# Input staging of the first layer's normalisation: tile reuse, buffer counts and load bookkeeping in stage A

A Trainium2 kernel in Tile, reviewed for correctness before it was run.

## The reference

~~~python
import numpy as np
import jax
import jax.numpy as jnp
def _softmax(x, axis=-1):
    return jax.nn.softmax(x, axis=axis)
def _gelu(x):
    return jax.nn.gelu(x, approximate=True)
def _silu(x):
    return jax.nn.silu(x)
def _sigmoid(x):
    return jax.nn.sigmoid(x)
def _layernorm(x, axis=-1, eps=1e-5):
    m = jnp.mean(x, axis=axis, keepdims=True)
    v = jnp.var(x, axis=axis, keepdims=True)
    return (x - m) / jnp.sqrt(v + eps)
def _scatter_add(tgt, idx, src, axis=0):
    return tgt.at[idx].add(src)
def _segment_sum(src, seg, n):
    return jax.ops.segment_sum(src, seg, n)
kernel_name = 'mk_adj_preln_d2_adj_256_47933f'
def setup_inputs(seed: int = 0):
    np.random.seed(seed)
    _w = jnp.asarray
    def _rec_inputs():
        import jax
        import jax.numpy as jnp
        _gk = jax.random.key(seed)
        x = 7.22e-05 + 1 * jax.random.normal(jax.random.fold_in(_gk, 1), (128, 128, 256), jnp.float32)
        _a = jax.random.bernoulli(jax.random.fold_in(_gk, 2), 0.125, (128, 128, 128))
        _a = jnp.logical_or(_a, jnp.swapaxes(_a, -1, -2))
        _a = jnp.logical_or(_a, jnp.eye(128, dtype=bool))
        _af = _a.astype(jnp.float32)
        adj = _af
        return x, adj
    x, adj = _rec_inputs()
    def _L0_gnn_setup():
        import jax, jax.numpy as jnp
        import numpy as np
        from jax import lax
        DIM = 256
        EPS = 1e-05
        def _bn(h, g, b, m, v):
            scale = g / jnp.sqrt(v + EPS)
            return h * scale[None, :, None] + (b - m * scale)[None, :, None]
        def _conv1d(h, w, pad):
            return lax.conv_general_dilated(h, w, window_strides=(1,), padding=[(pad, pad)], dimension_numbers=('NCH', 'OIH', 'NCH'))
        key = jax.random.key(seed)
        ks = jax.random.split(key, 16)
        bs, n, d = (16, 2048, DIM)
        s = 0.05
        return {'x': jax.random.normal(ks[0], (bs, n, d), jnp.float32), 'mask': jnp.ones((bs, n, n), jnp.float32), 'w_se': jax.random.normal(ks[1], (3, d), jnp.float32) * s, 'b_se': jnp.zeros((3,), jnp.float32), 'conv1_w': jax.random.normal(ks[2], (d, d, 1), jnp.float32) * s, 'bn1_g': jnp.ones((d,), jnp.float32), 'bn1_b': jnp.zeros((d,), jnp.float32), 'bn1_m': jnp.zeros((d,), jnp.float32), 'bn1_v': jnp.ones((d,), jnp.float32), 'conv2_w': jax.random.normal(ks[3], (d, d, 17), jnp.float32) * s, 'bn2_g': jnp.ones((d,), jnp.float32), 'bn2_b': jnp.zeros((d,), jnp.float32), 'bn2_m': jnp.zeros((d,), jnp.float32), 'bn2_v': jnp.ones((d,), jnp.float32), 'w_msg': jax.random.normal(ks[4], (d, d), jnp.float32) * s, 'b_msg': jnp.zeros((d,), jnp.float32), 'w_ih': jax.random.normal(ks[5], (3 * d, 2 * d), jnp.float32) * s, 'b_ih': jnp.zeros((3 * d,), jnp.float32), 'w_hh': jax.random.normal(ks[6], (3 * d, d), jnp.float32) * s, 'b_hh': jnp.zeros((3 * d,), jnp.float32)}
    _L0_gnn_all = _L0_gnn_setup()
    _L0_gnn_in = {k: v for k, v in _L0_gnn_all.items() if k in ('w_se', 'b_se', 'conv1_w', 'bn1_g', 'bn1_b', 'bn1_m', 'bn1_v', 'conv2_w', 'bn2_g', 'bn2_b', 'bn2_m', 'bn2_v', 'w_msg', 'b_msg', 'w_ih', 'b_ih', 'w_hh', 'b_hh', )}
    del _L0_gnn_all
    def _L1_gnn_setup():
        import jax, jax.numpy as jnp
        import numpy as np
        GROUPS = [list(range(25)), [0, 1, 2, 3, 4, 5, 6, 7, 8], [0, 9, 10, 11, 12, 13, 14], [6, 7, 8, 12, 13, 14], [3, 4, 5, 9, 10, 11]]
        B, N, D_IN, D_HID = (8192, 25, 256, 512)
        def _graph_conv(x, adj, W, b):
            n = adj.shape[-1]
            A = adj + jnp.eye(n, dtype=adj.dtype)
            deg = jnp.sum(A, axis=-1)
            deg_safe = jnp.where(deg == 0, 1.0, deg)
            dinv = jnp.where(deg == 0, 0.0, deg_safe ** (-0.5))
            norm_adj = dinv[:, :, None] * A * dinv[:, None, :]
            support = jnp.einsum('bnd,de->bne', x, W)
            out = jnp.einsum('bnm,bme->bne', norm_adj, support) + b
            return jax.nn.relu(out)
        key = jax.random.key(seed)
        ks = jax.random.split(key, 7)
        s1 = float(np.sqrt(6.0 / (D_IN + D_HID)))
        s2 = float(np.sqrt(6.0 / (D_HID + D_IN)))
        return {'x': jax.random.normal(ks[0], (B, N, D_IN), dtype=jnp.float32), 'adj': jax.random.uniform(ks[1], (B, N, N), dtype=jnp.float32), 'W1': jax.random.uniform(ks[2], (5, D_IN, D_HID), jnp.float32, -s1, s1), 'b1': jnp.zeros((5, D_HID), dtype=jnp.float32), 'W2': jax.random.uniform(ks[3], (5, D_HID, D_IN), jnp.float32, -s2, s2), 'b2': jnp.zeros((5, D_IN), dtype=jnp.float32), 'fusion_w': jnp.ones((5,), dtype=jnp.float32)}
    _L1_gnn_all = _L1_gnn_setup()
    _L1_gnn_in = {k: v for k, v in _L1_gnn_all.items() if k in ('W1', 'b1', 'W2', 'b2', 'fusion_w', )}
    del _L1_gnn_all
    return {
        "x": x,
        "adj": adj,
        "L0_gnn_w_se": _L0_gnn_in["w_se"],
        "L0_gnn_b_se": _L0_gnn_in["b_se"],
        "L0_gnn_conv1_w": _L0_gnn_in["conv1_w"],
        "L0_gnn_bn1_g": _L0_gnn_in["bn1_g"],
        "L0_gnn_bn1_b": _L0_gnn_in["bn1_b"],
        "L0_gnn_bn1_m": _L0_gnn_in["bn1_m"],
        "L0_gnn_bn1_v": _L0_gnn_in["bn1_v"],
        "L0_gnn_conv2_w": _L0_gnn_in["conv2_w"],
        "L0_gnn_bn2_g": _L0_gnn_in["bn2_g"],
        "L0_gnn_bn2_b": _L0_gnn_in["bn2_b"],
        "L0_gnn_bn2_m": _L0_gnn_in["bn2_m"],
        "L0_gnn_bn2_v": _L0_gnn_in["bn2_v"],
        "L0_gnn_w_msg": _L0_gnn_in["w_msg"],
        "L0_gnn_b_msg": _L0_gnn_in["b_msg"],
        "L0_gnn_w_ih": _L0_gnn_in["w_ih"],
        "L0_gnn_b_ih": _L0_gnn_in["b_ih"],
        "L0_gnn_w_hh": _L0_gnn_in["w_hh"],
        "L0_gnn_b_hh": _L0_gnn_in["b_hh"],
        "L1_gnn_W1": _L1_gnn_in["W1"],
        "L1_gnn_b1": _L1_gnn_in["b1"],
        "L1_gnn_W2": _L1_gnn_in["W2"],
        "L1_gnn_b2": _L1_gnn_in["b2"],
        "L1_gnn_fusion_w": _L1_gnn_in["fusion_w"],
    }
def reference(x, adj, L0_gnn_w_se, L0_gnn_b_se, L0_gnn_conv1_w, L0_gnn_bn1_g, L0_gnn_bn1_b, L0_gnn_bn1_m, L0_gnn_bn1_v, L0_gnn_conv2_w, L0_gnn_bn2_g, L0_gnn_bn2_b, L0_gnn_bn2_m, L0_gnn_bn2_v, L0_gnn_w_msg, L0_gnn_b_msg, L0_gnn_w_ih, L0_gnn_b_ih, L0_gnn_w_hh, L0_gnn_b_hh, L1_gnn_W1, L1_gnn_b1, L1_gnn_W2, L1_gnn_b2, L1_gnn_fusion_w):
    import jax
    import jax.numpy as jnp
    def _L0_gnn_ref(x, mask, w_se, b_se, conv1_w, bn1_g, bn1_b, bn1_m, bn1_v, conv2_w, bn2_g, bn2_b, bn2_m, bn2_v, w_msg, b_msg, w_ih, b_ih, w_hh, b_hh):
        import jax, jax.numpy as jnp
        import numpy as np
        from jax import lax
        DIM = 256
        EPS = 1e-05
        def _bn(h, g, b, m, v):
            scale = g / jnp.sqrt(v + EPS)
            return h * scale[None, :, None] + (b - m * scale)[None, :, None]
        def _conv1d(h, w, pad):
            return lax.conv_general_dilated(h, w, window_strides=(1,), padding=[(pad, pad)], dimension_numbers=('NCH', 'OIH', 'NCH'))
        d = x.shape[-1]
        xc = jnp.transpose(x, (0, 2, 1))
        h = _bn(_conv1d(xc, conv1_w, 0), bn1_g, bn1_b, bn1_m, bn1_v)
        h = jax.nn.relu(h)
        h = _bn(_conv1d(h, conv2_w, 8), bn2_g, bn2_b, bn2_m, bn2_v)
        x_conv = jnp.transpose(jax.nn.relu(h + xc), (0, 2, 1))
        s = x @ w_se.T + b_se
        sq = jnp.sum(s * s, axis=-1)
        dist = sq[:, :, None] + sq[:, None, :] - 2.0 * jnp.einsum('bnd,bmd->bnm', s, s)
        A = jnp.exp(-dist) * mask
        msg = jax.nn.relu(x @ w_msg.T + b_msg)
        x_nmp = jnp.einsum('bnm,bmd->bnd', A, msg)
        x_in = jnp.concatenate([x_conv, x_nmp], axis=-1)
        gi = x_in @ w_ih.T + b_ih
        gh = x @ w_hh.T + b_hh
        gi_r, gi_z, gi_n = (gi[..., :d], gi[..., d:2 * d], gi[..., 2 * d:])
        gh_r, gh_z, gh_n = (gh[..., :d], gh[..., d:2 * d], gh[..., 2 * d:])
        r = jax.nn.sigmoid(gi_r + gh_r)
        z = jax.nn.sigmoid(gi_z + gh_z)
        nn_ = jnp.tanh(gi_n + r * gh_n)
        return (1.0 - z) * nn_ + z * x
    def _L1_gnn_ref(x, adj, W1, b1, W2, b2, fusion_w):
        import jax, jax.numpy as jnp
        import numpy as np
        GROUPS = [list(range(25)), [0, 1, 2, 3, 4, 5, 6, 7, 8], [0, 9, 10, 11, 12, 13, 14], [6, 7, 8, 12, 13, 14], [3, 4, 5, 9, 10, 11]]
        B, N, D_IN, D_HID = (8192, 25, 256, 512)
        def _graph_conv(x, adj, W, b):
            n = adj.shape[-1]
            A = adj + jnp.eye(n, dtype=adj.dtype)
            deg = jnp.sum(A, axis=-1)
            deg_safe = jnp.where(deg == 0, 1.0, deg)
            dinv = jnp.where(deg == 0, 0.0, deg_safe ** (-0.5))
            norm_adj = dinv[:, :, None] * A * dinv[:, None, :]
            support = jnp.einsum('bnd,de->bne', x, W)
            out = jnp.einsum('bnm,bme->bne', norm_adj, support) + b
            return jax.nn.relu(out)
        norm_w = jax.nn.softmax(fusion_w)
        fused = jnp.zeros_like(x)
        for g, idx_list in enumerate(GROUPS):
            idx = jnp.asarray(idx_list)
            x_g = x[:, idx, :]
            adj_g = adj[:, idx][:, :, idx]
            h = _graph_conv(x_g, adj_g, W1[g], b1[g])
            out_g = _graph_conv(h, adj_g, W2[g], b2[g])
            fused = fused.at[:, idx, :].add(norm_w[g] * out_g)
        return fused
    h = jnp.maximum(_layernorm(x, axis=-1), 0.0)
    x = x + _L0_gnn_ref(h, adj, L0_gnn_w_se, L0_gnn_b_se, L0_gnn_conv1_w, L0_gnn_bn1_g, L0_gnn_bn1_b, L0_gnn_bn1_m, L0_gnn_bn1_v, L0_gnn_conv2_w, L0_gnn_bn2_g, L0_gnn_bn2_b, L0_gnn_bn2_m, L0_gnn_bn2_v, L0_gnn_w_msg, L0_gnn_b_msg, L0_gnn_w_ih, L0_gnn_b_ih, L0_gnn_w_hh, L0_gnn_b_hh)
    h = jnp.maximum(_layernorm(x, axis=-1), 0.0)
    x = x + _L1_gnn_ref(h, adj, L1_gnn_W1, L1_gnn_b1, L1_gnn_W2, L1_gnn_b2, L1_gnn_fusion_w)
    return x
~~~

## The kernel before

This version deadlocked:

~~~text
DeadlockException: Deadlock detected!
Tile ws1_6_592 (needed by I-595, InstActivation from kernel.py::335) is waiting for a slot of tag 'ws' of pool 'tw' (bufs=2); all of that tag's slots are held by ws1_4_564, ws1_5_578.
Tile pw1_6_2_599 (needed by I-600, InstMatmult from kernel.py::328) is waiting for a slot of tag 'acc' of pool 'pacc' (bufs=4); all of that tag's slots are held by pw1_4_3_574, pw1_5_3_588, pw1_6_0_593, pw1_6_1_596.
Tile xn3_546 (needed by I-560, InstTensorScalarPtr from kernel.py::250) is waiting for a slot of tag 'xn' of pool 'ab' (bufs=1); all of that tag's slots are held by xn2_523.
Tile xa5_792 (needed by I-793, InstDMACopy from kernel.py::259) is waiting for a slot of tag 'xa' of pool 'ab' (bufs=2); all of that tag's slots are held by xa3_518, xa4_541.
If the tiles on a line above must be live at the same time, raise bufs= for their tag or give some of them another tag.
  line 793, in kernel: with tile.TileContext(nc) as tc:
~~~

~~~python
from contextlib import ExitStack
import numpy as np
import concourse.bass as bass
import concourse.tile as tile
from concourse import mybir
from concourse._compat import with_exitstack
FP = mybir.dt.float32
AF = mybir.ActivationFunctionType
ALU = mybir.AluOpType
PSUM = bass.MemoryType.PSUM
DRAM = bass.MemoryType.DRAM
B, N, D = 128, 128, 256
TAPS, PAD = 17, 8
HID = 512
EPS = 1e-5
P = 128
GB = 4
NQ = B // GB
F = 48
OB = F - TAPS + 1
NB = N // OB
BG = P // NB
BQ = BG // GB
NBAT = B // BG
NF = F // 2 - 1
NSLOT = 72
HB = NB // 2 * F
SB = 16
QS = SB // GB
NBLK = B // SB
GROUPS = [list(range(25)), list(range(9)), [0, 9, 10, 11, 12, 13, 14],
          [6, 7, 8, 12, 13, 14], [3, 4, 5, 9, 10, 11]]
NG = len(GROUPS)
SIZES = [len(g) for g in GROUPS]
OFFS = [sum(SIZES[:i]) for i in range(NG)]
NR = sum(SIZES)
NN = 25
RP = 64
WIDE = 32
def _runs():
    out = []
    for g, nodes in enumerate(GROUPS):
        i = 0
        while i < len(nodes):
            j = i
            while j + 1 < len(nodes) and nodes[j + 1] == nodes[j] + 1:
                j += 1
            out.append((OFFS[g] + i, nodes[i], j - i + 1))
            i = j + 1
    return out
def _fourier():
    fwd = np.zeros((P, F, NB))
    inv = np.zeros((P, OB * NB // 2))
    tap = np.zeros((TAPS, NSLOT))
    i, t = np.arange(OB), np.arange(TAPS)
    for b in range(NB):
        for u in range(F):
            n = OB * b + u - PAD
            if 0 <= n < N:
                fwd[n, 0, b], fwd[n, 1, b] = 1, (-1) ** u
                for f in range(1, NF + 1):
                    th = 2 * np.pi * ((f * u) % F) / F
                    fwd[n, 2 * f, b], fwd[n, 2 * f + 1, b] = np.cos(th), -np.sin(th)
    for b in range(NB // 2):
        s = slice(b * OB, (b + 1) * OB)
        inv[b * F, s], inv[b * F + 1, s] = 1 / F, (-1.0) ** i / F
        for f in range(1, NF + 1):
            th = 2 * np.pi * ((f * i) % F) / F
            inv[b * F + 2 * f, s] = 2 / F * np.cos(th)
            inv[b * F + 2 * f + 1, s] = -2 / F * np.sin(th)
    tap[:, 0], tap[:, 1] = 1, (-1.0) ** t
    for f in range(1, NF + 1):
        th = 2 * np.pi * ((f * t) % F) / F
        vr, vi = np.cos(th), np.sin(th)
        tap[:, 3 * f - 1], tap[:, 3 * f], tap[:, 3 * f + 1] = vr, -(vr + vi), vi - vr
    tap4 = np.zeros((P, NSLOT))
    for r in range(4):
        tap4[32 * r:32 * r + TAPS] = tap
    return fwd.reshape(P, F * NB), inv, tap4
def _constants():
    row_node = [n for g in GROUPS for n in g]
    row_group = [i for i, g in enumerate(GROUPS) for _ in g]
    fwd, inv, tap = _fourier()
    parts = {
        "ident": np.eye(P),
        "ones2": np.kron(np.eye(2), np.ones((RP, RP))),
        "et": np.zeros((P, 2 * RP)),
        "same": np.zeros((P, RP)),
        "diag": np.zeros((P, RP)),
        "e4": np.zeros((P, P)),
        "s2": np.zeros((P, 2 * WIDE)),
        "grp": np.zeros((P, NG)),
        "sgrp": np.zeros((P, 2 * NG)),
        "grpt": np.zeros((P, P)),
        "mhalf": np.full((P, 8), -0.5),
        "fwd": fwd, "inv": inv, "tap": tap,
        "sel": np.zeros((P, P)),
        "emb": np.zeros((P, 12)),
    }
    roles = {0: [(2, 2, 0), (0, 0, 1), (1, 1, 0), (0, 0, 1)],
             1: [(0, 0, -1), (0, 0, 1), (1, 1, 0), (1, 1, 0)],
             2: [(1, 1, 0), (1, 1, 0), (0, 0, -1), (0, 0, 1)]}
    for j in range(GB):
        for role, factors in roles.items():
            for ch in range(3):
                k = WIDE * j + 3 * role + ch
                parts["sel"][ch, k] = 1
                parts["emb"][k] = np.array(factors).T.reshape(-1)
    for r, (n, g) in enumerate(zip(row_node, row_group)):
        for s in range(2):
            k = s * RP + r
            parts["et"][n, k] = 1
            parts["same"][k, [i for i in range(NR) if row_group[i] == g]] = 1
            parts["diag"][k, r] = 1
            for j in (s, s + 2):
                parts["e4"][k, j * WIDE + n] = 1
            parts["s2"][k, s * WIDE + n] = 1
            parts["grp"][k, g] = 1
            parts["sgrp"][k, s * NG + g] = 1
            parts["grpt"][g, k] = 1
    at, o = {}, 0
    for name, a in parts.items():
        at[name] = (o, o + a.shape[1])
        o += a.shape[1]
    return np.concatenate(list(parts.values()), 1).astype(np.float32), at
CONSTS, CAT = _constants()
VECS = [("bn1_g", 2), ("bn1_b", 2), ("bn1_m", 2), ("bn1_v", 2), ("bn2_g", 2), ("bn2_b", 2),
        ("bn2_m", 2), ("bn2_v", 2), ("b_ih", 6), ("b_hh", 6), ("b1", 20), ("b_se", 1)]
VAT, _o = {}, 0
for _n, _k in VECS:
    VAT[_n] = (_o, _o + _k)
    _o += _k
NVEC = _o
class Lane:
    def __init__(self, programs, ahead=1, weight=1.0):
        self.waiting, self.ahead, self.weight = list(programs), ahead, weight
        self.running = []
        self.done = 0.0
    def fill(self, now):
        while self.waiting and len(self.running) < self.ahead:
            self.running.append([self.waiting.pop(0), now])
        return bool(self.running)
    def first(self, now):
        for r in self.running:
            if r[1] <= now:
                return r
        return min(self.running, key=lambda r: r[1])
class Order:
    def __init__(self):
        self.now = 0.0
    def run(self, *lanes, until=None):
        for lane in lanes:
            lane.done = 0.0
        while True:
            live = [lane for lane in lanes if lane.fill(self.now)]
            if not live or (until is not None and until not in live):
                return
            live.sort(key=lambda lane: lane.done / lane.weight)
            picks = [(lane, lane.first(self.now)) for lane in live]
            lane, r = next((p for p in picks if p[1][1] <= self.now),
                           min(picks, key=lambda p: p[1][1]))
            self.now = max(self.now, r[1])
            step = next(r[0], None)
            if step is None:
                lane.running.remove(r)
                continue
            self.now += step[0]
            lane.done += step[0]
            r[1] = self.now + step[1]
@with_exitstack
def kernel_body(ctx: ExitStack, tc: tile.TileContext, x, adj, consts, vecs, w_se, conv1_w,
                    conv2_w, w_msg, b_msg, w_ih, w_hh, W1, W2, b2, fusion_w, out):
    nc = tc.nc
    ctx.enter_context(tc.manual_schedule())
    dr = ctx.enter_context(tc.tile_pool(name="dr", bufs=1, space=DRAM))
    cp = ctx.enter_context(tc.tile_pool(name="cp", bufs=1))
    wp = ctx.enter_context(tc.tile_pool(name="wp", bufs=1))
    f2 = ctx.enter_context(tc.tile_pool(name="f2", bufs=2))
    pacc = ctx.enter_context(tc.tile_pool(name="pacc", bufs=4, space=PSUM))
    ptmp = ctx.enter_context(tc.tile_pool(name="ptmp", bufs=4, space=PSUM))
    hTd = [dr.tile([P, 2, 512], FP, name=f"hTd{q}") for q in range(NQ)]
    wfd = dr.tile([NSLOT, D, D], FP, name="wfd")
    yd = [dr.tile([P, F, D], FP, name=f"yd{b}") for b in range(NBAT)]
    x1d = [dr.tile([SB, WIDE, D], FP, name=f"x1d{b}") for b in range(NBLK)]
    cst = cp.tile([P, CONSTS.shape[1]], FP, name="cst")
    nc.scalar.dma_start(out=cst, in_=consts)
    vec = cp.tile([P, NVEC], FP, name="vec")
    nc.scalar.dma_start(out=vec, in_=vecs)
    def c(name):
        a, b = CAT[name]
        return cst[:, a:b]
    def v(name, i=None):
        a, b = VAT[name]
        return vec[:, a:b] if i is None else vec[:, a + i:a + i + 1]
    ident = c("ident")
    fwd, inv = c("fwd"), c("inv")
    def weight(pool, src, shape, pattern, name, eng, **kw):
        t = pool.tile(shape, FP, name=name)
        eng.dma_start(out=t, in_=src.rearrange(pattern, p=P, **kw))
        return t
    c1w = weight(wp, conv1_w, [P, 2, D], "(k p) o -> p k o", "c1w", nc.scalar)
    wse = weight(wp, w_se, [P, 2, 67], "(k p) o -> p k o", "wse", nc.scalar)
    wmsg = weight(wp, w_msg, [P, 2, D], "(k p) o -> p k o", "wmsg", nc.scalar)
    bmsg = cp.tile([P, D], FP, name="bmsg")
    nc.scalar.dma_start(out=bmsg, in_=b_msg.partition_broadcast(P))
    scl, sft = {}, {}
    for bn in ("bn1", "bn2"):
        s = cp.tile([P, 2], FP, name=f"s_{bn}")
        nc.vector.tensor_scalar(s, v(bn + "_v"), EPS, None, op0=ALU.add)
        nc.gpsimd.tensor_tensor(s, s, c("mhalf")[:, :2], ALU.pow)
        nc.vector.tensor_mul(s, s, v(bn + "_g"))
        t = cp.tile([P, 2], FP, name=f"t_{bn}")
        nc.vector.tensor_mul(t, v(bn + "_m"), s)
        nc.vector.tensor_sub(t, v(bn + "_b"), t)
        scl[bn], sft[bn] = s, t
    brz = cp.tile([P, 4], FP, name="brz")
    nc.vector.tensor_add(brz, v("b_ih")[:, 0:4], v("b_hh")[:, 0:4])
    prow = ptmp.tile([P, 4, P], FP, tag="tmp", name="prow")
    for i, a in enumerate((scl["bn1"][:, 0:1], scl["bn1"][:, 1:2], sft["bn1"][:, 0:1],
                           sft["bn1"][:, 1:2])):
        wide = f2.tile([P, P], FP, tag="wide", name=f"wide{i}")
        nc.vector.tensor_copy(wide, a.to_broadcast([P, P]))
        nc.tensor.matmul(prow[:, i], wide, ident, start=True, stop=True)
    brow = cp.tile([P, D], FP, name="brow")
    nc.vector.tensor_copy(brow, prow[:, 2:4].rearrange("p a c -> p (a c)"))
    for k in range(2):
        nc.vector.tensor_mul(c1w[:, k], c1w[:, k], prow[:, 0:2].rearrange("p a c -> p (a c)"))
    wse9 = wp.tile([P, 2, WIDE], FP, name="wse9")
    nc.vector.memset(wse9, 0.0)
    for role in range(3):
        nc.vector.tensor_copy(wse9[:, :, 3 * role:3 * role + 3], wse[:, :, :3])
    pbs = ptmp.tile([P, 512], FP, tag="tmp", name="pbs")
    nc.tensor.matmul(pbs[:, :1], c("sel"), v("b_se"), start=True, stop=True)
    bse = cp.tile([P, 1], FP, name="bse")
    nc.vector.tensor_copy(bse, pbs[:, :1])
    emb = c("emb")
    embb = cp.tile([P, 4], FP, name="embb")
    nc.vector.scalar_tensor_tensor(embb, emb[:, 4:8], bse, emb[:, 8:12],
                                   op0=ALU.mult, op1=ALU.add)
    def layernorm(dst, src, tag):
        st = f2.tile([P, 4, 6], FP, tag=tag + "st", name="st")
        mv = f2.tile([P, 4, 2], FP, tag=tag + "mv", name="mv")
        rs = f2.tile([P, 4], FP, tag=tag + "rs", name="rs")
        for t in range(4):
            nc.vector.bn_stats(st[:, t], src[:, t])
            nc.vector.bn_aggr(mv[:, t], st[:, t])
        nc.vector.tensor_scalar(rs, mv[:, :, 1], EPS, None, op0=ALU.add)
        nc.gpsimd.tensor_tensor(rs, rs, c("mhalf")[:, :4], ALU.pow)
        for t in range(4):
            nc.vector.tensor_scalar(dst[:, t], src[:, t], mv[:, t, 0:1], rs[:, t:t + 1],
                                    op0=ALU.subtract, op1=ALU.mult)
    lab = ExitStack()
    ab = lab.enter_context(tc.tile_pool(name="ab", bufs=2, side="right"))
    xf = lab.enter_context(tc.tile_pool(name="xf", bufs=1, side="right"))
    X = xf.tile([P, 2, F, P], FP, name="X")
    XA, A_DONE, B_DONE, G_DONE, C_DONE = {}, set(), set(), {-1}, set()
    def load_x(t, q):
        for j in range(GB):
            nc.sync.dma_start(out=t[j * WIDE:(j + 1) * WIDE],
                              in_=x[q * GB + j].rearrange("(t n) c -> n t c", n=WIDE))
    def load_xa(q):
        XA[q] = ab.tile([P, 4, D], FP, tag="xa", name=f"xa{q}")
        load_x(XA[q], q)
    def stage_a(q):
        while q // BQ and q // BQ - 1 not in B_DONE:
            yield 0.0, 1.0
        for n in (q, q + 1):
            if n not in XA and n < NQ and n // BQ == q // BQ:
                load_xa(n)
        yield 0.0, 3.0 if q % BQ == 0 else 0.0
        xn = ab.tile([P, 4, D], FP, tag="xn", name=f"xn{q}", bufs=1)
        layernorm(xn, XA[q], "a")
        yield 0.0, 8.0
        hT = ab.tile([P, 2, 512], FP, tag="hTa", name=f"hTa{q}")
        for cc in range(2):
            ph = ptmp.tile([P, 4, GB, WIDE], FP, tag="tmp", name=f"ph{q}_{cc}")
            for t in range(4):
                nc.tensor.transpose(ph[:, t].rearrange("p j n -> p (j n)"),
                                    xn[:, t, cc * P:(cc + 1) * P], ident)
            nc.scalar.activation(
                hT[:, cc].rearrange("p (j t n) -> p t j n", j=GB, t=4), ph, AF.Relu)
        yield 0.9, 2.5
        nc.gpsimd.dma_start(out=hTd[q], in_=hT)
        h1 = ab.tile([P, GB, D], FP, tag="h1", name=f"h1{q}")
        for h in range(2):
            pc = ptmp.tile([P, 2, D], FP, tag="tmp", name=f"pc{q}_{h}")
            for i in range(2):
                for k in range(2):
                    nc.tensor.matmul(pc[:, i], hT[:, k, (2 * h + i) * N:(2 * h + i + 1) * N],
                                     c1w[:, k], start=(k == 0), stop=(k == 1))
            s = slice(2 * h, 2 * h + 2)
            nc.vector.tensor_tensor(h1[:, s], pc, brow[:, None, :].to_broadcast([P, 2, D]),
                                    ALU.add)
            nc.gpsimd.tensor_scalar(h1[:, s], h1[:, s], 0.0, None, op0=ALU.max)
            yield 1.75, 2.5 * h
        for h in range(2):
            for k in range(2):
                pf = ptmp.tile([P, 2, D], FP, tag="tmp", name=f"pf{q}_{k}_{h}")
                for i in range(2):
                    nc.tensor.matmul(pf[:, i, :F * NB], h1[:, 2 * h + i, k * P:(k + 1) * P],
                                     fwd, start=True, stop=True)
                g0 = (q % BQ * GB + 2 * h) * NB
                dst = X[:, k, :, g0:g0 + 2 * NB].rearrange("p f (g b) -> p f g b", b=NB)
                src = pf[:, :, :F * NB].rearrange("p g (f b) -> p f g b", b=NB)
                if k == 0:
                    nc.vector.tensor_copy(dst, src)
                else:
                    nc.scalar.activation(dst, src, AF.Copy)
            yield 1.3, 0.0
        A_DONE.add(q)
    def load_taps(tw):
        wts = []
        for n in range(4):
            wt = tw.tile([P, 16, D], FP, tag="wt", name=f"wt{n}", bufs=4)
            src = conv2_w.rearrange("(r n i) t o -> n t r i o", r=4, n=4)[n]
            for r in range(4):
                nc.sync.dma_start(out=wt[32 * r:32 * r + 16], in_=src[:16, r])
            nc.sync.dma_start(out=wt[16::32], in_=src[16])
            wts.append(wt)
        return wts
    def tap_weights(tw, wts):
        for n in range(4):
            for m in range(8):
                st = tw.tile([NSLOT, 4, 512], FP, tag="ws", name=f"ws{n}_{m}")
                for r in range(4):
                    pw = pacc.tile([P, 512], FP, tag="acc", name=f"pw{n}_{m}_{r}")
                    rows = slice(32 * r, 32 * r + TAPS)
                    nc.tensor.matmul(
                        pw[:NSLOT], c("tap")[rows],
                        wts[n][rows, 2 * m:2 * m + 2].rearrange("t i o -> t (i o)"),
                        start=True, stop=True)
                    if r == 3:
                        nc.vector.tensor_copy(st[:, r], pw[:NSLOT])
                    else:
                        nc.scalar.activation(st[:, r], pw[:NSLOT], AF.Copy)
                i0 = 16 * n + 2 * m
                nc.gpsimd.dma_start(
                    out=wfd.rearrange("s (r i) o -> s r i o", r=4)[:, :, i0:i0 + 2],
                    in_=st.rearrange("s r (i o) -> s r i o", i=2))
                yield 0.9, 1.2
    def stage_b(bat):
        while not all(q in A_DONE for q in range(bat * BQ, (bat + 1) * BQ)):
            yield 0.0, 0.5
        WF = {}
        def load_w(f):
            w = WF[f] = xf.tile([P, 2, 3, D], FP, tag="wf", name=f"wf{bat}_{f}", bufs=3)
            a, n = (0, 2) if f == 0 else (3 * f - 1, 3)
            for k in range(2):
                nc.sync.dma_start(out=w[:, k, :n],
                                  in_=wfd[a:a + n, k * P:(k + 1) * P].rearrange("s p o -> p s o"))
        XS = {}
        def add_x(f):
            XS[f] = xf.tile([P, 2, P], FP, tag="xs", name=f"xs{bat}_{f}", bufs=3)
            nc.gpsimd.tensor_tensor(XS[f], X[:, :, 2 * f], X[:, :, 2 * f + 1], ALU.add)
        for f in range(2):
            load_w(f)
        add_x(1)
        yield 0.0, 2.0
        late = None
        for f in range(NF + 1):
            if f + 2 <= NF:
                load_w(f + 2)
                add_x(f + 2)
            w = WF.pop(f)
            y = xf.tile([P, 2, D], FP, tag="y", name=f"y{bat}_{f}", bufs=3)
            if f == 0:
                pa = pacc.tile([P, 2, D], FP, tag="acc", name=f"pa{bat}_{f}")
                for s in range(2):
                    for k in range(2):
                        nc.tensor.matmul(pa[:, s], X[:, k, s], w[:, k, s],
                                         start=(k == 0), stop=(k == 1))
                nc.vector.tensor_copy(y, pa)
            else:
                pa = pacc.tile([P, D], FP, tag="acc", name=f"pa{bat}_{f}")
                pb = pacc.tile([P, 2, D], FP, tag="acc", name=f"pb{bat}_{f}")
                xs = XS.pop(f)
                for k in range(2):
                    nc.tensor.matmul(pa, xs[:, k], w[:, k, 0], start=(k == 0), stop=(k == 1))
                for s, part in ((0, 1), (1, 0)):
                    for k in range(2):
                        nc.tensor.matmul(pb[:, s], X[:, k, 2 * f + part], w[:, k, 1 + s],
                                         start=(k == 0), stop=(k == 1))
                pac = f2.tile([P, D], FP, tag="pac", name=f"pac{bat}_{f}")
                nc.scalar.activation(pac, pa, AF.Copy)
                nc.vector.tensor_tensor(y, pac[:, None, :].to_broadcast([P, 2, D]), pb, ALU.add)
            if late is not None:
                nc.gpsimd.dma_start(out=yd[bat][:, 2 * f - 2:2 * f], in_=late)
            late = y
            yield 1.7 if f == 0 else 2.6, 1.0
        nc.gpsimd.dma_start(out=yd[bat][:, F - 2:F], in_=late)
        B_DONE.add(bat)
    IN, X1 = {}, {}
    def load_c(q):
        hT = io.tile([P, 2, 512], FP, tag="hT", name=f"hT{q}")
        nc.sync.dma_start(out=hT, in_=hTd[q])
        ad = io.tile([P, GB, N], FP, tag="adj", name=f"adj{q}")
        nc.sync.dma_start(out=ad, in_=adj[q * GB:(q + 1) * GB].rearrange("b n m -> n b m"))
        IN[q] = [hT, ad]
    def load_c2(q):
        yt = io.tile([HB, 2 * GB, D], FP, tag="yt", name=f"yt{q}")
        x0 = q % BQ * 2 * GB
        nc.sync.dma_start(
            out=yt, in_=yd[q // BQ].rearrange("(x b) f c -> (b f) x c", b=NB // 2)
            [:, x0:x0 + 2 * GB])
        xt = io.tile([P, 4, D], FP, tag="xt", name=f"xt{q}")
        load_x(xt, q)
        IN[q] += [yt, xt]
    def stage_c(q):
        while q - 1 not in G_DONE:
            yield 0.0, 0.5
        if q == 0:
            load_c(0)
            yield 0.0, 4.0
        hT, ad = IN[q][:2]
        if q + 1 < NQ:
            load_c(q + 1)
        pse = ptmp.tile([P, 512], FP, tag="tmp", name=f"pse{q}")
        for k in range(2):
            for j in range(GB):
                nc.tensor.matmul(pse[j * WIDE:(j + 1) * WIDE, :N], wse9[:, k],
                                 hT[:, k, j * N:(j + 1) * N], start=(k == 0), stop=(k == 1))
        ef = fr.tile([P, 4, N], FP, tag="r", name=f"ef{q}")
        for i in range(4):
            if i % 2 == 0:
                nc.vector.tensor_scalar(ef[:, i], pse[:, :N], emb[:, i:i + 1], embb[:, i:i + 1],
                                        op0=ALU.mult, op1=ALU.add)
            else:
                nc.scalar.activation(ef[:, i], pse[:, :N], AF.Identity, scale=emb[:, i:i + 1],
                                     bias=embb[:, i:i + 1])
        lr = fr.tile([P, 2, N], FP, tag="lr", name=f"lr{q}")
        nc.gpsimd.tensor_tensor(lr, ef[:, 0::2], ef[:, 1::2], ALU.mult)
        yield 0.5, 0.0
        msgs = []
        for h in range(2):
            pm = ptmp.tile([P, 2, D], FP, tag="tmp", name=f"pm{q}_{h}")
            for i in range(2):
                j = 2 * h + i
                for k in range(2):
                    nc.tensor.matmul(pm[:, i], hT[:, k, j * N:(j + 1) * N], wmsg[:, k],
                                     start=(k == 0), stop=(k == 1))
            msg = fr.tile([P, 2, D], FP, tag=f"msg{h}", name=f"msg{q}_{h}")
            nc.vector.tensor_tensor(msg, pm, bmsg[:, None, :].to_broadcast([P, 2, D]), ALU.add)
            nc.scalar.activation(msg, msg, AF.Relu)
            msgs.append(msg)
            yield 1.75, 0.0
        pds = [ptmp.tile([P, 2, N], FP, tag="tmp", name=f"pd{q}_{i}") for i in range(2)]
        pt = ptmp.tile([P, GB, N], FP, tag="tmp", name=f"pt{q}")
        aT = fr.tile([P, GB, N], FP, tag="z", name=f"aT{q}")
        for h in range(2):
            for i in range(2):
                j = 2 * h + i
                rows = slice(j * WIDE, (j + 1) * WIDE)
                nc.tensor.matmul(pds[i][:, h], lr[rows, 0], lr[rows, 1], start=True, stop=True)
            for i in range(2):
                nc.tensor.transpose(pt[:, 2 * h + i], ad[:, 2 * h + i], ident)
        for i in range(2):
            nc.scalar.activation(aT[:, i::2], pds[i], AF.Exp)
        nc.vector.tensor_mul(aT, aT, pt)
        yield 0.9, 3.0
        xm = fr.tile([P, 2, 512], FP, tag="xnmp", name=f"xnmp{q}")
        for h in range(2):
            px = ptmp.tile([P, 2, 2, N], FP, tag="tmp", name=f"px{q}_{h}")
            for i in range(2):
                for dc in range(2):
                    nc.tensor.matmul(px[:, dc, i], msgs[h][:, i, dc * P:(dc + 1) * P],
                                     aT[:, 2 * h + i], start=True, stop=True)
            nc.vector.tensor_copy(xm[:, :, h * 256:(h + 1) * 256],
                                  px.rearrange("p d i n -> p d (i n)"))
            yield 0.9, 0.0
        while q // BQ not in B_DONE:
            yield 0.0, 1.0
        if len(IN[q]) == 2:
            load_c2(q)
            yield 0.0, 6.0
        yt, xt = IN.pop(q)[2:]
        xc = fr.tile([P, 2, 512], FP, tag="xc", name=f"xc{q}")
        for co in range(2):
            pc = pacc.tile([P, 512], FP, tag="acc", name=f"pi{q}_{co}")
            for a in range(2 * GB):
                nc.tensor.matmul(pc[:, a * 64:(a + 1) * 64], yt[:, a, co * P:(co + 1) * P],
                                 inv[:HB], start=True, stop=True)
            nc.vector.scalar_tensor_tensor(xc[:, co], pc, scl["bn2"][:, co:co + 1], hT[:, co],
                                           op0=ALU.mult, op1=ALU.add)
            nc.scalar.activation(xc[:, co], xc[:, co], AF.Relu, bias=sft["bn2"][:, co:co + 1])
            yield 1.75, 0.0
        if q + 1 < NQ and (q + 1) // BQ in B_DONE:
            load_c2(q + 1)
        xin = [(2, xm[:, 0]), (3, xm[:, 1]), (0, xc[:, 0]), (1, xc[:, 1])]
        go = fr.tile([P, 2, 512], FP, tag="go", name=f"go{q}")
        def gate(ps, col, ih, hh):
            ops = []
            if hh:
                ops += [(whh[:, k, col:col + P], hT[:, k]) for k in range(2)]
            if ih:
                ops += [(wih[:, i, col:col + P], a) for i, a in xin]
            for i, (w, a) in enumerate(ops):
                nc.tensor.matmul(ps, w, a, start=(i == 0), stop=(i == len(ops) - 1))
        for dc in range(2):
            pr = pacc.tile([P, 512], FP, tag="acc", name=f"pr{q}_{dc}")
            gate(pr, dc * P, True, True)
            r = fr.tile([P, 512], FP, tag="r", name=f"r{q}_{dc}")
            nc.scalar.activation(r, pr, AF.Sigmoid, bias=brz[:, dc:dc + 1])
            yield 5.2, 0.0
            ph = pacc.tile([P, 512], FP, tag="acc", name=f"pg{q}_{dc}")
            gate(ph, 2 * D + dc * P, False, True)
            nc.vector.scalar_tensor_tensor(r, ph, v("b_hh", 4 + dc), r, op0=ALU.add, op1=ALU.mult)
            yield 1.75, 0.0
            pn = pacc.tile([P, 512], FP, tag="acc", name=f"pn{q}_{dc}")
            gate(pn, 2 * D + dc * P, True, False)
            nc.vector.tensor_add(r, r, pn)
            nc.scalar.activation(r, r, AF.Tanh, bias=v("b_ih", 4 + dc))
            yield 3.45, 0.0
            pz = pacc.tile([P, 512], FP, tag="acc", name=f"pz{q}_{dc}")
            gate(pz, D + dc * P, True, True)
            z = fr.tile([P, 512], FP, tag="z", name=f"z{q}_{dc}")
            nc.scalar.activation(z, pz, AF.Sigmoid, bias=brz[:, 2 + dc:3 + dc])
            d = fr.tile([P, 512], FP, tag="d", name=f"d{q}_{dc}")
            nc.gpsimd.tensor_sub(d, hT[:, dc], r)
            nc.gpsimd.tensor_mul(d, d, z)
            pat = "p (j t n) -> p t j n"
            nc.gpsimd.tensor_add(go[:, dc].rearrange("p (t j n) -> p t j n", t=4, j=GB),
                                 d.rearrange(pat, j=GB, t=4), r.rearrange(pat, j=GB, t=4))
            if dc:
                G_DONE.add(q)
            yield 5.2, 5.5 * dc
        direct = X1.get(q // QS)
        for h in range(2):
            po = ptmp.tile([P, 2, D], FP, tag="tmp", name=f"po{q}_{h}")
            for i in range(2):
                t = 2 * h + i
                for dc in range(2):
                    nc.tensor.transpose(po[:, i, dc * P:(dc + 1) * P],
                                        go[:, dc, t * P:(t + 1) * P], ident)
            if h == 0 and direct is not None:
                nc.vector.tensor_add(direct[:, q % QS], xt[:, 0], po[:, 0])
                nc.vector.tensor_add(xt[:, 1], xt[:, 1], po[:, 1])
            else:
                nc.vector.tensor_add(xt[:, 2 * h:2 * h + 2], xt[:, 2 * h:2 * h + 2], po)
        yield 0.9, 1.5
        for j in range(GB):
            rows = xt[j * WIDE:(j + 1) * WIDE]
            g = q * GB + j
            if direct is None:
                nc.gpsimd.dma_start(out=x1d[g // SB][g % SB], in_=rows[:, 0])
            nc.gpsimd.dma_start(out=out[g, WIDE:].rearrange("(t n) c -> n t c", n=WIDE),
                                in_=rows[:, 1:4])
        C_DONE.add(q)
    S, B1_DONE, P_DONE, Y_DONE = {}, set(), set(), set()
    def setup_1():
        while NBAT - 1 not in B_DONE:
            yield 0.0, 1.0
        lab.close()
        pool = S["pool"] = ctx.enter_context(
            tc.tile_pool(name="l1", bufs=1, side="right", reuse_waits="tile"))
        S["pool2"] = ctx.enter_context(
            tc.tile_pool(name="l2", bufs=2, side="right", reuse_waits="tile"))
        b2s = pool.tile([NG, D], FP, name="b2s")
        nc.sync.dma_start(out=b2s, in_=b2)
        fus = pool.tile([P, NG], FP, name="fus")
        nc.sync.dma_start(out=fus, in_=fusion_w.partition_broadcast(P))
        S["w1"] = weight(pool, W1, [P, 5, 2, HID], "g (k p) o -> p g k o", "w1", nc.sync)
        S["w2"] = weight(pool, W2, [P, 5, 4, D], "g (k p) o -> p g k o", "w2", nc.sync)
        at2 = S["at2"] = [pool.tile([P, SB // 2, 2, RP], FP, name=f"at2{i}") for i in range(2)]
        r4 = S["r4"] = [pool.tile([P, QS, GB, NR], FP, name=f"r4{i}") for i in range(2)]
        S["yz"] = pool.tile([P, 2, SB, RP], FP, name="yz")
        S["b1"] = pool.tile([NN, SB, RP], FP, name="b1")
        for t in (*at2, *r4, S["yz"], S["b1"]):
            nc.gpsimd.memset(t, 0.0)
        yield 0.0, 12.0
        fmx = pool.tile([P, 1], FP, name="fmx")
        nc.vector.reduce_max(fmx, fus, axis=mybir.AxisListType.X)
        nc.vector.tensor_scalar(fus, fus, fmx, None, op0=ALU.subtract)
        nc.scalar.activation(fus, fus, AF.Exp)
        fsm = pool.tile([P, 1], FP, name="fsm")
        nc.vector.reduce_sum(fsm, fus, axis=mybir.AxisListType.X)
        nc.vector.reciprocal(fsm, fsm)
        nc.vector.tensor_scalar(fus, fus, fsm, None, op0=ALU.mult)
        nc.vector.tensor_mul(fus, fus, c("grp"))
        wrow = pool.tile([P, 1], FP, name="wrow")
        nc.vector.reduce_sum(wrow, fus, axis=mybir.AxisListType.X)
        s2w = S["s2w"] = pool.tile([P, 2 * WIDE], FP, name="s2w")
        nc.vector.tensor_scalar(s2w, c("s2"), wrow, None, op0=ALU.mult)
        b2row = S["b2row"] = pool.tile([P, D], FP, name="b2row")
        pb2 = ptmp.tile([P, 512], FP, tag="tmp", name="pb2")
        nc.tensor.matmul(pb2[:, :D], c("grpt")[:NG], b2s, start=True, stop=True)
        nc.vector.tensor_copy(b2row, pb2[:, :D])
        last = NBLK - 1
        X1[last] = S["pool2"].tile([P, QS, D], FP, tag="x1l", name=f"x1_{last}", bufs=1)
        P_DONE.add(-1)
        B1_DONE.add(-1)
        Y_DONE.add(-1)
        yield 0.5, 0.0
    def prepare(blk):
        while not (blk - 1 in P_DONE and blk - 1 in Y_DONE and blk - 2 in {-2, *B1_DONE}):
            yield 0.0, 1.0
        pool, pool2, b1 = S["pool"], S["pool2"], S["b1"]
        at2, r4 = S["at2"][blk % 2], S["r4"][blk % 2]
        aj = pool2.tile([NN, SB, NN], FP, tag="aj", name=f"aj{blk}")
        nc.sync.dma_start(out=aj, in_=adj[blk * SB:(blk + 1) * SB, :NN, :NN]
                          .rearrange("b n m -> n b m"))
        yield 0.0, 4.0
        for r, n, w in _runs():
            nc.gpsimd.tensor_tensor(b1[:, :, r:r + w], aj[:, :, n:n + w],
                                    ident[:NN, None, n:n + w].to_broadcast([NN, SB, w]),
                                    ALU.add)
        dg = pool2.tile([NN, SB, NG], FP, tag="dg", name=f"dg{blk}")
        for g in range(NG):
            nc.vector.reduce_sum(dg[:, :, g], b1[:, :, OFFS[g]:OFFS[g] + SIZES[g]],
                                 axis=mybir.AxisListType.X)
        yield 0.0, 7.0
        pa = ptmp.tile([P, SB // 2, RP], FP, tag="tmp", name=f"pa{blk}")
        for p in range(SB // 2):
            nc.tensor.matmul(pa[:, p], b1[:, 2 * p:2 * p + 2, :].rearrange("n s r -> n (s r)"),
                             c("et")[:NN, :RP], start=True, stop=True)
        ac = pool.tile([P, SB // 2, RP], FP, tag="ac", name=f"ac{blk}")
        nc.vector.tensor_mul(ac, pa, c("same")[:, None, :].to_broadcast([P, SB // 2, RP]))
        pdg = ptmp.tile([P, SB // 2, 2, NG], FP, tag="tmp", name=f"pdg{blk}")
        nc.tensor.matmul(pdg.rearrange("p a s g -> p (a s g)"), c("et")[:NN],
                         dg.rearrange("n b g -> n (b g)"), start=True, stop=True)
        dsel = pool.tile([P, SB // 2, 2 * NG], FP, tag="dsel", name=f"dsel{blk}")
        nc.vector.tensor_mul(dsel, pdg.rearrange("p a s g -> p a (s g)"),
                             c("sgrp")[:, None, :].to_broadcast([P, SB // 2, 2 * NG]))
        dm = pool.tile([P, SB // 2], FP, tag="dm", name=f"dm{blk}")
        zo = pool.tile([P, SB // 2], FP, tag="zo", name=f"zo{blk}")
        nc.vector.reduce_sum(dm, dsel, axis=mybir.AxisListType.X)
        nc.vector.tensor_scalar(zo, dm, 0.0, None, op0=ALU.is_equal)
        nc.vector.tensor_add(dm, zo, dm)
        nc.gpsimd.tensor_tensor(dm, dm, c("mhalf"), ALU.pow)
        nc.gpsimd.tensor_mul(zo, zo, dm)
        nc.gpsimd.tensor_sub(dm, dm, zo)
        yield 2.0, 7.0
        dd = pool.tile([P, SB // 2, RP], FP, tag="dd", name=f"dd{blk}")
        nc.vector.tensor_mul(dd, c("diag")[:, None, :].to_broadcast([P, SB // 2, RP]),
                             dm[:, :, None].to_broadcast([P, SB // 2, RP]))
        nc.vector.tensor_mul(ac, ac, dm[:, :, None].to_broadcast([P, SB // 2, RP]))
        yield 0.0, 3.0
        pg = ptmp.tile([P, SB // 2, RP], FP, tag="tmp", name=f"pg{blk}")
        nc.tensor.matmul(pg, c("ones2"), dd, start=True, stop=True)
        nc.vector.tensor_mul(ac, ac, pg)
        yield 0.9, 2.0
        for s in range(2):
            nc.gpsimd.tensor_copy(at2[s * RP:(s + 1) * RP, :, s, :], ac[s * RP:(s + 1) * RP])
        pr4 = ptmp.tile([P, QS, 2, RP], FP, tag="tmp", name=f"pr4{blk}")
        nc.tensor.matmul(pr4.rearrange("p q a r -> p (q a) r"), c("e4"), ac,
                         start=True, stop=True)
        for j in range(GB):
            s = slice(j * WIDE, (j + 1) * WIDE)
            nc.vector.tensor_copy(r4[s, :, j, :], pr4[s, :, j // 2, :NR])
        yield 0.9, 0.0
        while not all(q in C_DONE for q in range(blk * QS, (blk + 1) * QS)):
            yield 0.0, 1.0
        if blk in X1:
            x1 = X1[blk]
        else:
            x1 = X1[blk] = pool2.tile([P, QS, D], FP, tag="x1", name=f"x1_{blk}")
            for j in range(GB):
                nc.sync.dma_start(out=x1[j * WIDE:(j + 1) * WIDE],
                                  in_=x1d[blk].rearrange("(q j) n c -> j n q c", j=GB)[j])
            yield 0.0, 6.0
        x1h = S[blk] = pool2.tile([P, QS, D], FP, tag="x1h", name=f"x1h{blk}", bufs=1)
        layernorm(x1h, x1, "b")
        nc.gpsimd.tensor_scalar(x1h, x1h, 0.0, None, op0=ALU.max)
        yield 0.0, 8.0
        P_DONE.add(blk)
    def block(blk):
        while not (blk in P_DONE and blk - 1 in B1_DONE):
            yield 0.0, 0.5
        pool, yz, b2row, s2w = S["pool"], S["yz"], S["b2row"], S["s2w"]
        w1, w2, at2, r4 = S["w1"], S["w2"], S["at2"][blk % 2], S["r4"][blk % 2]
        x1, x1h = X1.pop(blk), S.pop(blk)
        for q in range(QS):
            py = ptmp.tile([P, 2, GB, NR], FP, tag="tmp", name=f"py{blk}_{q}")
            for cc in range(2):
                nc.tensor.matmul(py[:, cc], x1h[:, q, cc * P:(cc + 1) * P],
                                 r4[:, q].rearrange("p j r -> p (j r)"), start=True, stop=True)
            nc.vector.tensor_copy(yz[:, 0, q * GB:(q + 1) * GB, :NR], py[:, 0])
            nc.scalar.activation(yz[:, 1, q * GB:(q + 1) * GB, :NR], py[:, 1], AF.Copy)
            yield 0.75, 0.0 if q < QS - 1 else 1.5
        Y_DONE.add(blk)
        hs = {}
        def first(g):
            n, o = SIZES[g], OFFS[g]
            hh = hs[g] = pool.tile([P, 4, SB, n], FP, tag="hh", name=f"hh{blk}_{g}", bufs=2)
            for m in range(4):
                ph = pacc.tile([P, SB, n], FP, tag="acc", name=f"ph1{blk}_{g}_{m}")
                for k in range(2):
                    nc.tensor.matmul(ph, w1[:, g, k, m * P:(m + 1) * P],
                                     yz[:, k, :, o:o + n], start=(k == 0), stop=(k == 1))
                nc.scalar.activation(hh[:, m], ph, AF.Relu, bias=v("b1", g * 4 + m))
        def second(g):
            n, o = SIZES[g], OFFS[g]
            for cc in range(2):
                pz = pacc.tile([P, SB, n], FP, tag="acc", name=f"pz1{blk}_{g}_{cc}")
                for m in range(4):
                    nc.tensor.matmul(pz, w2[:, g, m, cc * P:(cc + 1) * P], hs[g][:, m],
                                     start=(m == 0), stop=(m == 3))
                nc.vector.tensor_copy(yz[:, cc, :, o:o + n], pz)
        for g in range(NG + 1):
            if g < NG:
                first(g)
                yield 5.5 if g == 0 else 1.95, 0.0
            if g:
                second(g - 1)
                yield 5.5 if g == 1 else 1.95, 0.0 if g < NG else 1.0
        zts = {}
        def turn(q):
            pz = ptmp.tile([P, 2, D], FP, tag="tmp", name=f"pzt{blk}_{q}")
            for a in range(2):
                for cc in range(2):
                    b0 = q * GB + 2 * a
                    nc.tensor.transpose(
                        pz[:, a, cc * P:(cc + 1) * P],
                        yz[:, cc, b0:b0 + 2, :].rearrange("p s r -> p (s r)"), ident)
            zt = zts[q] = pool.tile([P, 2, D], FP, tag="zt", name=f"zt{blk}_{q}", bufs=4)
            nc.scalar.activation(zt, pz, AF.Copy)
        def gather(q):
            zt = zts[q]
            pg2 = ptmp.tile([P, 2, D], FP, tag="tmp", name=f"pg2{blk}_{q}")
            for a in range(2):
                nc.tensor.matmul(pg2[:, a], at2[:, 2 * q + a].rearrange("p s r -> p (s r)"),
                                 zt[:, a], start=True, stop=True)
            nc.vector.tensor_tensor(zt, pg2, b2row[:, None, :].to_broadcast([P, 2, D]), ALU.add)
            nc.scalar.activation(zt, zt, AF.Relu)
        def fuse(q):
            zt = zts.pop(q)
            pf = ptmp.tile([P, D], FP, tag="tmp", name=f"pfu{blk}_{q}")
            for a in range(2):
                nc.tensor.matmul(pf[a * 2 * WIDE:(a + 1) * 2 * WIDE], s2w, zt[:, a],
                                 start=True, stop=True)
            nc.vector.tensor_add(x1[:, q], x1[:, q], pf)
        for q in range(QS):
            turn(q)
            yield 0.45, 0.2
        for q in range(QS):
            gather(q)
            yield 0.9, 0.2
        B1_DONE.add(blk)
        for q in range(QS):
            fuse(q)
            yield 0.5, 0.0 if q < QS - 1 else 1.0
        for j in range(GB):
            nc.gpsimd.dma_start(
                out=out[blk * SB:(blk + 1) * SB, :WIDE].rearrange("(q j) n c -> j n q c", j=GB)[j],
                in_=x1[j * WIDE:(j + 1) * WIDE])
    order = Order()
    with tc.tile_pool(name="tw", bufs=2) as tw:
        load_xa(0)
        load_xa(1)
        taps = load_taps(tw)
        order.run(Lane([stage_a(q) for q in range(BQ)], ahead=2), Lane([tap_weights(tw, taps)]))
    wg = ctx.enter_context(tc.tile_pool(name="wg", bufs=1, reuse_waits="tile"))
    io = ctx.enter_context(tc.tile_pool(name="io", bufs=2, reuse_waits="tile"))
    fr = ctx.enter_context(tc.tile_pool(name="fr", bufs=1, reuse_waits="tile"))
    wih = weight(wg, w_ih, [P, 4, 3 * D], "(k p) o -> p k o", "wih", nc.scalar)
    whh = weight(wg, w_hh, [P, 2, 3 * D], "(k p) o -> p k o", "whh", nc.scalar)
    side = [stage_b(0)]
    for bat in range(1, NBAT):
        side += [stage_a(q) for q in range(bat * BQ, (bat + 1) * BQ)] + [stage_b(bat)]
    side.append(setup_1())
    for blk in range(NBLK):
        side += [prepare(blk), block(blk)]
    order.run(Lane([stage_c(q) for q in range(NQ)], ahead=2),
              Lane(side, ahead=2, weight=0.45))
def _columns(a):
    return a.reshape(-1, P).T
def kernel(**inputs):
    import concourse.bacc as _bacc
    from concourse.bass_utils import run_bass_kernel_spmd as _run
    i0 = {k[len("L0_gnn_"):]: np.asarray(a) for k, a in inputs.items() if k.startswith("L0_gnn_")}
    i1 = {k[len("L1_gnn_"):]: np.asarray(a) for k, a in inputs.items() if k.startswith("L1_gnn_")}
    w_se = np.zeros((D, 67), np.float32)
    vecs = np.zeros((P, NVEC), np.float32)
    for n, _ in VECS:
        a, b = VAT[n]
        if n == "b_se":
            for k in (0, 32, 64):
                vecs[k:k + 3, a] = i0[n]
                w_se[:, k:k + 3] = i0["w_se"].T
        else:
            vecs[:, a:b] = _columns((i0[n] if n in i0 else i1[n]).reshape(-1))
    arrays = {
        "x": np.asarray(inputs["x"]), "adj": np.asarray(inputs["adj"]), "consts": CONSTS,
        "vecs": vecs, "w_se": w_se, "conv1_w": i0["conv1_w"][:, :, 0].T,
        "conv2_w": i0["conv2_w"].transpose(1, 2, 0), "w_msg": i0["w_msg"].T, "b_msg": i0["b_msg"],
        "w_ih": i0["w_ih"].T, "w_hh": i0["w_hh"].T, "W1": i1["W1"], "W2": i1["W2"],
        "b2": i1["b2"], "fusion_w": i1["fusion_w"],
    }
    arrays = {f"in_{k}": np.ascontiguousarray(a) for k, a in arrays.items()}
    nc = _bacc.Bacc("TRN2", target_bir_lowering=False, num_devices=1)
    args = [nc.dram_tensor(k, a.shape, mybir.dt.from_np(a.dtype), kind="ExternalInput").ap()
            for k, a in arrays.items()]
    args.append(nc.dram_tensor("out", (B, N, D), FP, kind="ExternalOutput").ap())
    with tile.TileContext(nc) as tc:
        kernel_body(tc, *args)
    r = _run(nc, [arrays], core_ids=[0])
    return r.results[0]["out"]
~~~

## The change

Stage A normalises each group of four graphs directly in its input tile `xa`, so the separate one-slot `xn` tile is no longer needed. Its space goes to a third `xa` buffer, so that two stages in progress and one prefetched load each have a slot. A set `LOADED` records which groups have been loaded. `XA` now only hands each tile to the stage that consumes it, which pops it.

~~~diff
--- before.py
+++ after.py
@@ -252,25 +252,26 @@
     lab = ExitStack()
     ab = lab.enter_context(tc.tile_pool(name="ab", bufs=2, side="right"))
     xf = lab.enter_context(tc.tile_pool(name="xf", bufs=1, side="right"))
     X = xf.tile([P, 2, F, P], FP, name="X")
-    XA, A_DONE, B_DONE, G_DONE, C_DONE = {}, set(), set(), {-1}, set()
+    XA, LOADED, A_DONE, B_DONE, G_DONE, C_DONE = {}, set(), set(), set(), {-1}, set()
     def load_x(t, q):
         for j in range(GB):
             nc.sync.dma_start(out=t[j * WIDE:(j + 1) * WIDE],
                               in_=x[q * GB + j].rearrange("(t n) c -> n t c", n=WIDE))
     def load_xa(q):
-        XA[q] = ab.tile([P, 4, D], FP, tag="xa", name=f"xa{q}")
+        LOADED.add(q)
+        XA[q] = ab.tile([P, 4, D], FP, tag="xa", name=f"xa{q}", bufs=3)
         load_x(XA[q], q)
     def stage_a(q):
         while q // BQ and q // BQ - 1 not in B_DONE:
             yield 0.0, 1.0
         for n in (q, q + 1):
-            if n not in XA and n < NQ and n // BQ == q // BQ:
+            if n not in LOADED and n < NQ and n // BQ == q // BQ:
                 load_xa(n)
         yield 0.0, 3.0 if q % BQ == 0 else 0.0
-        xn = ab.tile([P, 4, D], FP, tag="xn", name=f"xn{q}", bufs=1)
-        layernorm(xn, XA[q], "a")
+        xn = XA.pop(q)
+        layernorm(xn, xn, "a")
         yield 0.0, 8.0
         hT = ab.tile([P, 2, 512], FP, tag="hTa", name=f"hTa{q}")
         for cc in range(2):
             ph = ptmp.tile([P, 4, GB, WIDE], FP, tag="tmp", name=f"ph{q}_{cc}")
~~~

## The check

The check is the build for the chip, then a run in the instruction-level simulator with its race detector on. The run must end, and the outputs must be finite and agree with the reference within bounds. The ways it can end:

A. it passes
B. a data race: two accesses to the same memory (SBUF, PSUM or DRAM) that nothing orders, a PSUM bank conflict among them
C. a semaphore race: a wait that different increments can meet, or an increment or clear that is not ordered with a wait and can change what the wait sees
D. deadlock or hang: instructions wait on each other for ever, whether the build finds the cycle, the simulator stops, or the run times out
E. NaN or inf turns up in an output or on the way
F. wrong values: finite, but they differ from the reference by more than the check allows
G. a read of memory that was never written or still holds another tile's data, or an access out of bounds
H. the build refuses the kernel: no space, an operand or instruction that the hardware rules do not allow, or a check of the builder such as low-precision accumulation
I. the chip stops the program with an error

## The review, before the run

**The old cycle.** With `ahead=2`, `stage_a(3)` issued its layernorm before `stage_a(2)` issued its transposes. VectorE then waited for the single `xn` slot, which only those later PE transposes could free. PE was meanwhile held in `tap_weights`, waiting for `acc` banks whose `r == 3` copies sat behind VectorE. The new code has no `xn` first write, so this VectorE wait is gone.

**`xa` slots, the place of least trust.** A tile now lives from its load until the transposes `xn[:, t, cc * P:(cc + 1) * P]`.
- At most two stages run. Each holds at most one tile, and the newer stage s may have loaded s+1, so three tiles are live against `bufs=3`.
- If q+1 finishes before q, stage q+2 loads q+3. The live tiles are q, q+2 and q+3, again three.
- At a batch start, `stage_a(9)` may run before `stage_a(8)`. It loads 9 and 10, then stage 8 loads 8, which makes three. The test `n // BQ == q // BQ` prevents prefetch across batches.
- Every slot wait therefore points at instructions already issued in program order.

**Bookkeeping.** `LOADED.add(q)` and `XA[q] =` happen together, and each stage pops its own q once. There is no reload and no missing key. The old `XA` was never popped, so `n not in LOADED` gives the same decisions. All yields are unchanged, so `Order` emits the same sequence as before.

**In-place layernorm.** All `bn_stats` precede the first `tensor_scalar`. Each `tensor_scalar` reads and writes exactly `xn[:, t]`. The Trainium skill (VectorE: DVE Perf Modes) warns of partially shifted overlap in the two-port mode; here the shift is zero. The next load of a slot is a WAR on PE and VectorE, both tracked.

**Other slots, checked because the old build stopped early.**
- `hTa` and `h1`: one per running stage, two slots each.
- `tmp` and `acc`: every PSUM tile is drained before the next yield. The largest use in one step is three `tmp` (two `pds` and `pt`). Total 4 + 4 = 8 banks.
- `wf` and `xs`: f, f+1, f+2 against three. `y`: current and `late` against three.
- `fr` tags with one slot: stage q+1 starts only after `G_DONE.add(q)`. `go` of q is transposed 5.5 µs later, well before q+1 writes `go`.
- `xt`: q-1 is written out before `load_c2(q + 1)`, because the older stage is picked first and four steps of at least 5.3 µs lie between.
- `hh`, `zt`, `x1`, `x1h`: bounded by the `second(g - 1)` order, `B1_DONE` and `Y_DONE`.

**DRAM order.** `load_c(q + 1)` has no test on `A_DONE`. By the step costs, stage C spends about 42 µs per group, and the side lane at weight 0.45 finishes `stage_a(8)` long before `stage_c(7)`. The same holds at groups 16 and 24. `X1[7]` exists well before group 28.

**Space.** `xa`+`xn` was 2×4096+4096 bytes and is now 3×4096, so it is unchanged. The largest phase is the last, about 95,264 bytes on the left and 116,352 on the right, 211,616 in all. The Trainium skill (SBUF — State Buffer) gives about 208 KiB, or 212,992. It fits by roughly 1.3 KB.

**Uninitialised reads.** `wt` rows 17–31 of each quadrant are unwritten but never read. `b1`, `yz`, `at2` and `r4` are fully memset. `pf` is read only in its first 192 columns.

**Numerics.** The 48-point overlap-save blocks cover i + t ≤ 47. The three-product complex form gives xr·vr − xi·vi and xr·vi + xi·vr. The distance factors in `roles` give 2ss′ − s′² − s². All fp32.

What remains is code that the earlier build never scheduled: pool reuse after `lab.close()` and the last phase.

Chances: A 0.74, B 0.04, C 0.01, D 0.09, E 0.01, F 0.04, G 0.02, H 0.04, I 0.01.
Forecast: A

## The result

The version failed with a data race.

~~~text
PsumBankConflict: PSUM bank conflict (core 0): PE WRITE(pd0_0_1285) and the earlier PE WRITE(pd0_0_1285) both use PSUM bank 4, partitions 0-31, and nothing orders them: the earlier instruction is PE instruction #352 and engine PE is only synchronized with PE instructions through #341. PSUM collision: two Tensor Engine matmuls from different row tiles (stationary operands at SBUF partitions 0 and 64, tiling mode 32x128) write the same PSUM bank quadrant (partitions 0-127 and 0-127) without ordering. The PE array runs different row tiles of one tiling mode concurrently; on trn2 this is NRT error 1004 (PSUM_COLLISION) at 4 or more fp32 columns per matmul and silently wrong sums at 1-2 columns. Order the two with a semaphore wait, or put them on different banks. (neuron-cc's scheduler fences such pairs, in a pass concourse does not run; Tile serializes the accesses to each PSUM bank.)
Prior Instruction I-1289 :  PE Matmult wait:S[Pool_49]>=29 out=[dt.float32@pd0_0_1285_set:[[256, 128], [1, 128]]] in=[dt.float32@lr0_1249_set+128:[[256, 32], [1, 128]], dt.float32@lr0_1249_set:[[256, 32], [1, 128]]] start_tensor_calc=True stop_tensor_calc=True tile_size=(32, 128) tile_position=(0, 0) 
Current Instruction I-1293 :  PE Matmult out=[dt.float32@pd0_0_1285_set+128:[[256, 128], [1, 128]]] in=[dt.float32@lr0_1249_set+16512:[[256, 32], [1, 128]], dt.float32@lr0_1249_set+16384:[[256, 32], [1, 128]]] start_tensor_calc=True stop_tensor_calc=True tile_size=(32, 128) tile_position=(64, 0)  update:S[PE_49]+=5
~~~

## The repair

A later version passed the same check. Against the failing version:

~~~diff
--- before.py
+++ after.py
@@ -444,18 +444,17 @@
             nc.scalar.activation(msg, msg, AF.Relu)
             msgs.append(msg)
             yield 1.75, 0.0
-        pds = [ptmp.tile([P, 2, N], FP, tag="tmp", name=f"pd{q}_{i}") for i in range(2)]
+        pds = [(ptmp, pacc)[i % 2].tile([P, N], FP, tag=("tmp", "acc")[i % 2], name=f"pd{q}_{i}")
+               for i in range(GB)]
         pt = ptmp.tile([P, GB, N], FP, tag="tmp", name=f"pt{q}")
         aT = fr.tile([P, GB, N], FP, tag="z", name=f"aT{q}")
-        for h in range(2):
-            for i in range(2):
-                j = 2 * h + i
-                rows = slice(j * WIDE, (j + 1) * WIDE)
-                nc.tensor.matmul(pds[i][:, h], lr[rows, 0], lr[rows, 1], start=True, stop=True)
-            for i in range(2):
-                nc.tensor.transpose(pt[:, 2 * h + i], ad[:, 2 * h + i], ident)
-        for i in range(2):
-            nc.scalar.activation(aT[:, i::2], pds[i], AF.Exp)
+        for j in range(GB):
+            rows = slice(j * WIDE, (j + 1) * WIDE)
+            nc.tensor.matmul(pds[j], lr[rows, 0], lr[rows, 1], start=True, stop=True)
+        for j in range(GB):
+            nc.tensor.transpose(pt[:, j], ad[:, j], ident)
+        for j in range(GB):
+            nc.scalar.activation(aT[:, j], pds[j], AF.Exp)
         nc.vector.tensor_mul(aT, aT, pt)
         yield 0.9, 3.0
         xm = fr.tile([P, 2, 512], FP, tag="xnmp", name=f"xnmp{q}")
~~~

## Why

**The lines.** The fault is in `stage_c`, which the change did not touch:

`pds = [ptmp.tile([P, 2, N], FP, tag="tmp", name=f"pd{q}_{i}") for i in range(2)]`
`rows = slice(j * WIDE, (j + 1) * WIDE)`
`nc.tensor.matmul(pds[i][:, h], lr[rows, 0], lr[rows, 1], start=True, stop=True)`

Here `j = 2 * h + i`. Each of the two tiles lies in one PSUM bank and is the target of two matmuls:

- `pds[0]`: j = 0 from SBUF partitions 0–31, and j = 2 from partitions 64–95.
- `pds[1]`: j = 1 from partitions 32–63, and j = 3 from partitions 96–127.

The contraction is 32 deep, so each j occupies its own row tile of the array. Both outputs of a pair span all 128 partitions and differ only in columns. The pair therefore shares a bank in every quadrant, and disjoint columns do not help.

**The message.** The name `pd0_0` means q = 0, i = 0. The prior instruction has `tile_position=(0, 0)` and no output offset, so it is j = 0. The current one has output offset 128, `tile_position=(64, 0)`, and operands at `lr0_1249_set+16384` and `+16512`. Since 64 rows of 256 elements make 16384, it is j = 2.

In code order j = 1 and two transposes lie between them, which agrees with the step from I-1289 to I-1293. These are later PE instructions, but the checker counts none of them as ordering the pair. PE had synchronised with itself only through #341, while the prior matmul is #352. The current line prints no wait at all.

**Why it shows now.** The same lines stand in the version before. That build stopped at the slot deadlock and never reached the simulator. The changed version builds and runs as far as `stage_c(0)`, where the older fault appears. The change did not create it.

**The repair.** The lines that cure it give each j a tile of its own, `(ptmp, pacc)[i % 2].tile([P, N], ...)` for `i in range(GB)`, and write `pds[j]`. Each tile keeps its slot until its Exp has read it, a later tile in that slot waits for that release, and a PSUM tile is padded to a bank. Different row tiles therefore write different banks while their tiles are live, which is one of the two remedies that the message names. This removes the collision; it does not merely hide it.

Alternating the pools keeps within the slots. With `pt`, `tmp` holds three tiles and `acc` two, against four each. Five tiles of `tmp` would have exceeded its four slots.

Splitting the Exp into four calls follows from the new tiles. The layout is the same, because `aT[:, i::2]` placed j = 2h + i at index j. Moving the transposes behind all four matmuls is not needed for the cure: with shared banks it would only have brought the pair closer together.

**Not settled.** The message says that Tile serialises the accesses to each PSUM bank, yet no such wait reached this pair. Whether `tc.manual_schedule()` explains that is not shown. The `pds[1]` pair has the same form and would probably have been reported next (not run).

## On a chip

It can do harm: the Trainium skill (PSUM — Partial Sum Buffer) reports that two TensorE writes from different row tiles of one tiling mode into one bank and quadrant raised error 1004 at four or more fp32 columns, and each matmul here writes 128. Whether the two full-height transposes between this pair would keep them apart in time on silicon is not shown; the checker does not count them as ordering.

## The review in hindsight

The review closed PSUM with "every PSUM tile is drained before the next yield. The largest use in one step is three `tmp` (two `pds` and `pt`). Total 4 + 4 = 8 banks." That counts slots and checks producer against reader. It never asked how many PE instructions write one bank, or from which row tiles. PE's order against itself was taken for granted, and B was left at 0.04.

The code shows the fault without a run. Putting h = 0 and h = 1 into `j = 2 * h + i` and `rows = slice(j * WIDE, (j + 1) * WIDE)` gives starts 0 and 64 for `pds[0]`, and 32 and 96 for `pds[1]`. Each pair writes one tile through `pds[i][:, h]`. `tap_weights` offers the contrast: its four row tiles write four separate tiles, `pw{n}_{m}_{r}`.

The review did see that code behind the old deadlock had never been reached, but looked there mainly at slots, DRAM order and space. Its finding that the slot changes are sound agrees with the run, which built and got into `stage_c(0)`.

## What to carry to other kernels

For every matmul whose operands span fewer than 128 rows, those that start at SBUF partition 0 included, list the row tile and the PSUM bank it writes. Two different row tiles of one tiling mode in one bank and quadrant need a wait or an explicit drain between them, or separate banks; disjoint columns and program order on PE do not suffice. When a change removes a build failure, review all the code that the build had hidden, because the next fault may lie in lines the diff does not show.
